# A change to a kernel

A Trainium2 kernel in Tile. Each change is traced through the code before it is run; then its result is given, and at the end why.

## The inputs

From the reference program:

~~~python
kernel_name = 'mk_gnn_ffn_d1_gnn_r8_61fc6c'
~~~

The reference program's inputs, by name, type and shape:

~~~text
x: float32 [384, 1024]
src: int32 [12288]
dst: int32 [12288]
edge_type_5: int32 [12288]
L0_gnn_edge_type_weights: float32 [4]
L0_gnn_wq: float32 [1024, 1024]
L0_gnn_bq: float32 [1024]
L0_gnn_wk: float32 [1024, 1024]
L0_gnn_bk: float32 [1024]
L0_gnn_wv: float32 [1024, 1024]
L0_gnn_bv: float32 [1024]
L0_gnn_wiq: float32 [1024, 1024]
L0_gnn_biq: float32 [1024]
L0_gnn_wik: float32 [1024, 1024]
L0_gnn_bik: float32 [1024]
L0_gnn_wiv: float32 [1024, 1024]
L0_gnn_biv: float32 [1024]
L0_gnn_wo: float32 [1024, 1024]
L0_gnn_bo: float32 [1024]
L0_ffn_w1_w: float32 [512, 1024]
L0_ffn_w1_s: float32 [512]
L0_ffn_w2_w: float32 [512, 1024]
L0_ffn_w2_s: float32 [512]
L0_ffn_h1_w: float32 [512, 512]
L0_ffn_h1_s: float32 [512]
L0_ffn_h2_w: float32 [512, 512]
L0_ffn_h2_s: float32 [512]
L0_ffn_w3_w: float32 [1024, 512]
L0_ffn_w3_s: float32 [1024]
~~~

## The kernel

This version passes the check below.

~~~python
from contextlib import ExitStack
import concourse.bass as bass
import concourse.tile as tile
from concourse import mybir
from concourse.masks import make_identity
from concourse._compat import with_exitstack
FP = mybir.dt.float32
FR = mybir.dt.float32r
BF = mybir.dt.bfloat16
HF = mybir.dt.float16
I32 = mybir.dt.int32
U16 = mybir.dt.uint16
AF = mybir.ActivationFunctionType
ALU = mybir.AluOpType
N = 384
F = 1024
FH = 512
E = 12288
H = 16
D = 64
P = 128
NT = N // P
KF = F // P
KH = FH // P
NCOL = E // P
HN = N // 2
HK = KF // 2
DEEP = 2
AHEAD = 3
CHUNK = 8
CELLS = N * N
EPS = 1e-5
FAR = 1e30
BQ, BK, BV, BIQ, BIK, W1S, W2S, H1S, H2S = 0, 8, 16, 24, 32, 40, 44, 48, 52
NVEC = 56
@with_exitstack
def gnn_ffn_kernel(ctx: ExitStack, tc: tile.TileContext, x, edges, etw, vecs, rows,
                   wq, wiq, wk, wik, wv, wiv, wo, w1, w2, h1, h2, w3, out):
    nc = tc.nc
    const = ctx.enter_context(tc.tile_pool(name="const", bufs=1))
    wpool = ctx.enter_context(tc.tile_pool(name="weights", bufs=4))
    act = ctx.enter_context(tc.tile_pool(name="act", bufs=1))
    stage = ctx.enter_context(tc.tile_pool(name="stage", bufs=2))
    small = ctx.enter_context(tc.tile_pool(name="small", bufs=4))
    ps_mm = ctx.enter_context(tc.tile_pool(name="ps_mm", bufs=2, space=bass.MemoryType.PSUM))
    engines = mybir.EngineType
    order = ctx.enter_context(ExitStack())
    order.enter_context(tc.manual_schedule(
        engines={engines.SP, engines.Activation, engines.DVE, engines.PE}))
    xs = act.tile([P, NT, F], FP, name="xs")
    for queue, c in ((nc.sync, slice(0, FH)), (nc.scalar, slice(FH, F))):
        queue.dma_start(xs[:, 0, c], x[:P, c])
    for t in (1, 2):
        nc.sync.dma_start(xs[:, t, :], x[t * P:(t + 1) * P, :])
    ed = const.tile([P, 3, NCOL], I32, name="ed")
    nc.scalar.dma_start(ed, edges)
    wt = const.tile([P, 4], FP, name="wt")
    vec = const.tile([P, NVEC], FP, name="vec")
    row = const.tile([P, 2, F], FP, name="row")
    def load_small():
        nc.sync.dma_start(vec, vecs)
        nc.sync.dma_start(wt, bass.AP(tensor=etw.tensor, offset=etw.offset, ap=[[0, P], [1, 4]]))
    def load_rows(at, first, n):
        nc.sync.dma_start(row[:, at:at + n, :], bass.AP(
            tensor=rows.tensor, offset=rows.offset + first * F, ap=[[0, P], [F, n], [1, F]]))
    def load_w(name, parts, rounded=False, between=None):
        w = wpool.tile([P, 8 * FH], FR if rounded else FP, tag="w", name=name)
        views, at = [], 0
        for src, c0, c1 in parts:
            k, n = src.shape[0] // P, c1 - c0
            v = w[:, at:at + k * n].rearrange("p (k n) -> p k n", k=k)
            queue = nc.gpsimd if rounded else nc.sync
            cuts = (0, n // 2, n) if between else (0, n)
            for a, b in zip(cuts, cuts[1:]):
                tc.keep_in_program_order(queue.dma_start(
                    v[:, :, a:b], src[:, c0 + a:c0 + b].rearrange("(k p) n -> p k n", p=P)))
                if a == 0 and between:
                    between()
            views.append(v)
            at += k * n
        return views
    ident = const.tile([P, P], FP, name="ident")
    make_identity(nc, ident)
    eps = const.tile([P, 1], FP, name="eps")
    nc.vector.memset(eps, EPS)
    ones = const.tile([P, 1], FP, name="ones")
    nc.vector.memset(ones, 1.0)
    negw = const.tile([P, 4], FP, name="negw")
    biks = const.tile([P, KF], FP, name="biks")
    nmask = const.tile([P, NT, N], FP, name="nmask")
    def statistics(t, st, i):
        nc.vector.bn_stats(st[:, i, :], xs[:, t, i * FH:(i + 1) * FH])
    def moments(t, st=None):
        if st is None:
            st = small.tile([P, 2, 6], FP, name="st")
            for i in range(2):
                statistics(t, st, i)
        mv = small.tile([P, 2], FP, name="mv")
        nc.vector.bn_aggr(mv, st.rearrange("p a b -> p (a b)"))
        sd = small.tile([P, 1], FP, name="sd")
        nc.scalar.activation(sd, mv[:, 1:2], AF.Sqrt, bias=eps, scale=1.0)
        rs = small.tile([P, 1], FP, name="rs")
        nc.vector.reciprocal(rs, sd)
        mr = small.tile([P, 1], FP, name="mr")
        nc.vector.scalar_tensor_tensor(mr, mv[:, 0:1], -1.0, rs, op0=ALU.mult, op1=ALU.mult)
        return mv, rs, mr
    def layernorm(t, xn, st=None):
        mv, rs, mr = moments(t, st)
        nc.vector.tensor_scalar(xn[:, :FH], xs[:, t, :FH], mv[:, 0:1], rs,
                                op0=ALU.subtract, op1=ALU.mult)
        nc.scalar.activation(xn[:, FH:], xs[:, t, FH:], AF.Identity, bias=mr, scale=rs)
    def matmul_T(w, src, o):
        nk = w.shape[1]
        ps = ps_mm.tile([P, 512], FP, tag="mm", name="ps")
        for k in range(nk):
            nc.tensor.matmul(ps[:, :N], lhsT=w[:, k, o * P:(o + 1) * P], rhs=src[:, k, :],
                             start=(k == 0), stop=(k == nk - 1))
        return ps[:, :N]
    def matmul_R(w, src, t):
        nk = w.shape[1]
        ps = ps_mm.tile([P, 512], FP, tag="mm", name="ps")
        for k in range(nk):
            nc.tensor.matmul(ps[:, :w.shape[2]], lhsT=src[:, k, t * P:(t + 1) * P], rhs=w[:, k, :],
                             start=(k == 0), stop=(k == nk - 1))
        return ps[:, :w.shape[2]]
    halves = lambda name, w: [(f"{name}{i}", [(w, i * FH, (i + 1) * FH)]) for i in range(2)]
    plan = (halves("wq", wq) + halves("wiq", wiq) + halves("wv", wv) + halves("wiv", wiv)
            + halves("wk", wk) + halves("wik", wik) + halves("wo", wo))
    ffn = [("w1", [(w1, 0, FH)]), ("w2", [(w2, 0, FH)]),
           ("h12", [(h1, 0, FH), (h2, 0, FH)]), ("w3", [(w3, 0, F)])]
    early = []
    queue = []
    def prefetch(between=None):
        if plan:
            queue.append(load_w(*plan.pop(0), between=between))
    prefetch(load_small)
    pieces = [(w, i) for w in (w1, w2, h1, h2, w3)
              for i in range(w.shape[0] * w.shape[1] // (P * F))]
    lows = const.tile([P, len(pieces)], FP, name="lows")
    def inspect(raws):
        for raw in raws:
            at = lows.shape[1] - len(pieces)
            w, i = pieces.pop(0)
            nc.sync.dma_start(raw, bass.AP(tensor=w.tensor, offset=w.offset + i * P * F,
                                           ap=[[F, P], [1, F]]))
            low = raw.bitcast(U16).rearrange("p (f two) -> p f two", two=2)[:, :, 0]
            nc.scalar.activation(low, low, AF.Copy, accum_out=lows[:, at:at + 1])
    q2T = act.tile([P, KF, N], FP, name="q2T")
    xT = act.tile([P, KF, N], FP, tag="xT", name="xT")
    with tc.tile_pool(name="edge", bufs=1) as ep, tc.tile_pool(name="krow", bufs=2) as krp, \
            tc.tile_pool(name="table", bufs=1, space=bass.MemoryType.DRAM) as dram:
        tab = dram.tile([CELLS + DEEP * P, 1], FP, name="tab")
        keyd = dram.tile([NCOL, P], FP, name="keyd")
        nc.gpsimd.memset(nmask, 0.0)
        for t in range(NT):
            nc.gpsimd.affine_select(nmask[:, t, :], nmask[:, t, :], pattern=[[1, N]], base=-t * P,
                                    channel_multiplier=-1, compare_op=ALU.not_equal, fill=1.0)
        jp = ep.tile([P, DEEP * P], I32, name="jp")
        nc.gpsimd.iota(jp, pattern=[[1, DEEP * P]], base=0, channel_multiplier=-1)
        spare = ep.tile([P, CHUNK], FP, name="spare")
        nc.gpsimd.iota(spare, pattern=[[0, CHUNK // DEEP], [P, DEEP]], base=CELLS,
                       channel_multiplier=1, allow_small_or_imprecise_dtypes=True)
        later = jp.bitcast(FP)
        bare = ep.tile([P, NT, N], FP, name="bare")
        edf = ep.tile([P, 2, NCOL], FP, name="edf")
        key = ep.tile([P, NCOL], FP, name="key")
        keyr = ep.tile([NCOL, P], FP, name="keyr")
        sp = ep.tile([P, 4, 4], FP, name="sp")
        sts = [small.tile([P, 2, 6], FP, name="st") for _ in range(NT)]
        mvs, sds, rss, mrs, xn = {}, {}, {}, {}, {}
        wide, narrow = slice(0, FH), slice(FH, F)
        def warm(n):
            pt = ps_up.tile([P, 4, P], FP, tag="up", name="pw")
            for i in range(n):
                nc.tensor.transpose(pt[:, i % 4, :], ident, ident)
        def deviation(t):
            mvs[t] = small.tile([P, 2], FP, name="mv")
            nc.vector.bn_aggr(mvs[t], sts[t].rearrange("p a b -> p (a b)"))
            sds[t] = small.tile([P, 1], FP, name="sd")
            nc.scalar.activation(sds[t], mvs[t][:, 1:2], AF.Sqrt, bias=eps, scale=1.0)
        def scales(t):
            rss[t] = small.tile([P, 1], FP, name="rs")
            nc.vector.reciprocal(rss[t], sds[t])
            mrs[t] = small.tile([P, 1], FP, name="mr")
            nc.vector.scalar_tensor_tensor(mrs[t], mvs[t][:, 0:1], -1.0, rss[t],
                                           op0=ALU.mult, op1=ALU.mult)
            xn[t] = stage.tile([P, F], FP, tag="stage", name="xn")
        def normal(t):
            nc.vector.tensor_scalar(xn[t][:, wide], xs[:, t, wide], mvs[t][:, 0:1], rss[t],
                                    op0=ALU.subtract, op1=ALU.mult)
            nc.scalar.activation(xn[t][:, narrow], xs[:, t, narrow], AF.Identity, bias=mrs[t],
                                 scale=rss[t])
        pts = {}
        def turned(t):
            for g in range(2):
                pts[t, g] = ps_up.tile([P, 4, P], FP, tag="up", name="pt")
                for i in range(4):
                    k = 4 * g + i
                    nc.tensor.transpose(pts[t, g][:, i, :], xn[t][:, k * P:(k + 1) * P], ident)
        def evicted(t, g, copy):
            copy(xT[:, 4 * g:4 * g + 4, t * P:(t + 1) * P], pts.pop((t, g)))
        with tc.tile_pool(name="ps_up", bufs=5, space=bass.MemoryType.PSUM) as ps_up:
            warm(24)
            statistics(0, sts[0], 0)
            statistics(0, sts[0], 1)
            deviation(0)
            statistics(1, sts[1], 0)
            scales(0)
            normal(0)
            turned(0)
            warm(10)
            statistics(1, sts[1], 1)
            deviation(1)
            evicted(0, 0, nc.scalar.copy)
            statistics(2, sts[2], 0)
            scales(1)
            normal(1)
            evicted(0, 1, nc.scalar.copy)
            turned(1)
            statistics(2, sts[2], 1)
            deviation(2)
            nc.vector.tensor_copy(edf, ed[:, 0:2, :])
            scales(2)
            normal(2)
            evicted(1, 0, nc.scalar.copy)
            nc.vector.scalar_tensor_tensor(key, edf[:, 0, :], float(N), edf[:, 1, :],
                                           op0=ALU.mult, op1=ALU.add)
            turned(2)
            kt = ps_mm.tile([P, 512], FP, tag="mm", name="kt")
            nc.tensor.transpose(kt[:NCOL, :P], key, ident)
            evicted(1, 1, nc.scalar.copy)
            evicted(2, 0, nc.vector.tensor_copy)
            evicted(2, 1, nc.scalar.copy)
            nc.vector.tensor_copy(keyr, kt[:NCOL, :P])
            nc.sync.dma_start(keyd, keyr)
        nc.vector.scalar_tensor_tensor(sp[:, 0, :], wt, -1.0, wt, op0=ALU.mult, op1=ALU.max)
        nc.scalar.activation(sp[:, 1, :], sp[:, 0, :], AF.Exp, scale=-1.0)
        nc.scalar.activation(sp[:, 2, :], sp[:, 1, :], AF.Ln, bias=1.0, scale=1.0)
        nc.vector.tensor_scalar(later, jp, 0.0, None, op0=ALU.is_gt)
        nc.vector.tensor_scalar(bare, nmask, 0.0, FAR, op0=ALU.is_equal, op1=ALU.mult)
        nc.vector.scalar_tensor_tensor(sp[:, 3, :], wt, 0.0, sp[:, 2, :], op0=ALU.max, op1=ALU.add)
        nc.vector.tensor_scalar(negw, sp[:, 3, :], -1.0, None, op0=ALU.mult)
        nc.vector.scalar_tensor_tensor(bare, nmask, negw[:, 3:4], bare, op0=ALU.mult, op1=ALU.add)
        cells = tab[:CELLS, 0].rearrange("(t p m) -> p t m", t=NT, p=P)
        cnt = ep.tile([P, NCOL], FP, name="cnt")
        cell = ep.tile([P, NCOL], I32, name="cell")
        val = ep.tile([P, NCOL], FP, name="val")
        def values():
            ty = ep.tile([P, NCOL], I32, name="ty")
            nc.vector.tensor_scalar(ty, ed[:, 2, :], 3.0, None, op0=ALU.add)
            ty3 = ep.tile([P, NCOL], I32, name="ty3")
            nc.vector.tensor_single_scalar(ty3, ty, 3, op=ALU.bitwise_and)
            for j in range(4):
                vj = ep.tile([P, NCOL], FP, tag="vj", name="vj")
                nc.vector.tensor_scalar(vj if j else val, ty3, float(j), negw[:, j:j + 1],
                                        op0=ALU.is_equal, op1=ALU.mult)
                if j:
                    nc.vector.tensor_add(val, val, vj)
        def keys(c0):
            n = min(CHUNK + DEEP - 1, NCOL - c0)
            kr = krp.tile([P, CHUNK + DEEP - 1, P], FP, tag="kr", name="kr")
            src = keyd[c0:c0 + n, :]
            nc.sync.dma_start(kr[:, :n, :], bass.AP(tensor=src.tensor, offset=src.offset,
                                                    ap=[[0, P], [P, n], [1, P]]))
            return kr.rearrange("p c j -> p (c j)")
        def targets(c0, krf):
            for j in range(CHUNK):
                c = c0 + j
                w = min(DEEP, NCOL - c) * P
                jk = krp.tile([P, DEEP * P], BF, tag="jk", name="jk")
                nc.vector.scalar_tensor_tensor(jk[:, :w], krf[:, j * P:j * P + w], key[:, c:c + 1],
                                               later[:, :w], op0=ALU.is_equal, op1=ALU.mult,
                                               accum_out=cnt[:, c:c + 1])
            s = slice(c0, c0 + CHUNK)
            lost = krp.tile([P, CHUNK], FP, tag="lost", name="lost")
            nc.vector.scalar_tensor_tensor(lost, cnt[:, s], 0.0, spare, op0=ALU.is_gt, op1=ALU.mult)
            nc.vector.tensor_tensor(cell[:, s], key[:, s], lost, op=ALU.max)
        sent = []
        def after(ins, earlier):
            tc.add_manual_dep(ins, earlier.name, mybir.DependencyInfo(
                mybir.DependencyClass.Sync, mybir.DependencyReason.DATA), reason="table")
        def scatter(c0):
            for c in range(c0, c0 + CHUNK):
                i = nc.gpsimd.indirect_dma_start(
                    out=tab, in_=val[:, c:c + 1], in_offset=None,
                    out_offset=bass.IndirectOffsetOnAxis(ap=cell[:, c:c + 1], axis=0)).ins
                for other in sent[-DEEP + 1:]:
                    tc.declare_no_dep(i, other, reason="no cell in common")
                if len(sent) >= DEEP:
                    after(i, sent[-DEEP])
                sent.append(i)
        nc.vector.tensor_scalar(biks, vec[:, BIK:BIK + KF], -0.125, None, op0=ALU.mult)
        krs = [keys(0)]
        nc.sync.dma_start(cells, bare)
        def chunk():
            c0 = len(sent)
            if c0 + CHUNK < NCOL:
                krs.append(keys(c0 + CHUNK))
            targets(c0, krs.pop(0))
            if c0 == 0:
                values()
            scatter(c0)
        def project(src, name, bias):
            dst = act.tile([P, KF, N], FP, tag="t", name=name, bufs=2)
            for half in range(2):
                (w,) = queue.pop(0)
                for i in range(4):
                    o = 4 * half + i
                    ps = matmul_T(w, src, i)
                    nc.scalar.activation(dst[:, o, :], ps, AF.Identity, bias=bias[:, o:o + 1])
                prefetch()
            return dst
        def minus(to, a, b):
            nc.vector.tensor_tensor(to, a, b, op=ALU.subtract)
        def row_sums(src, tag):
            sums = act.tile([P, 4, HK, HN], FP, tag=tag, name="sums")
            s1, s2, s3, s4 = (sums[:, i] for i in range(4))
            (a11, a12), (a21, a22) = ([src[:, k:k + HK, r:r + HN] for k in (0, HK)]
                                      for r in (0, HN))
            minus(s3, a11, a21)
            nc.vector.tensor_add(s1, a21, a22)
            minus(s2, s1, a11)
            minus(s4, a12, s2)
            return s1, s2, s3, s4
        def blocks(at=0):
            left, right = queue[at][0], queue[at + 1][0]
            return left[:, :HK, :], right[:, :HK, :], left[:, HK:, :], right[:, HK:, :]
        def third(at=0):
            b11, b12, b21, b22 = blocks(at)
            t3 = tp.tile([P, HK, FH], FP, tag="t3", name="t3")
            minus(t3, b22, b12)
            return t3
        def first():
            b11, b12, b21, b22 = blocks()
            minus(b12, b12, b11)
        def product(w, x):
            ps = [ps_st.tile([P, 2, 256], FP, tag="st", name="ps") for _ in range(2)]
            for o in range(4):
                for k in range(HK):
                    nc.tensor.matmul(ps[o // 2][:, o % 2, :HN], lhsT=w[:, k, o * P:(o + 1) * P],
                                     rhs=x[:, k, :], start=(o % 2, k) == (0, 0),
                                     stop=(o % 2, k) == (1, HK - 1))
            return [p[:, :, :HN] for p in ps]
        def project_fast(src, sums, t3, dst, bias, beside):
            b11, b12, b21, b22 = blocks()
            s1, s2, s3, s4 = sums
            a11, a12, a22 = src[:, :HK, :HN], src[:, HK:, :HN], src[:, HK:, HN:]
            c11, c12, c21, c22 = (dst[:, o:o + HK, r:r + HN] for r, o in
                                  ((0, 0), (0, HK), (HN, 0), (HN, HK)))
            def plus(to, ps, more):
                for p in range(2):
                    o = slice(2 * p, 2 * p + 2)
                    nc.vector.tensor_add(to[:, o, :], ps[p], more[:, o, :])
            def finish(to, ps, more, column):
                for o in range(4):
                    nc.vector.scalar_tensor_tensor(
                        to[:, o, :], ps[o // 2][:, o % 2, :], bias[:, column + o:column + o + 1],
                        more[:, o, :], op0=ALU.add, op1=ALU.add)
            m1 = product(b11, a11)
            for p in range(2):
                nc.scalar.copy(c11[:, 2 * p:2 * p + 2, :], m1[p])
            beside[0]()
            m7 = product(t3, s3)
            nc.vector.tensor_add(b11, b11, t3)
            beside[1]()
            m6 = product(b11, s2)
            plus(c12, m6, c11)
            plus(c21, m7, c12)
            m2 = product(b21, a12)
            beside[2]()
            finish(c11, m2, c11, 0)
            minus(b21, b21, b11)
            m5 = product(b12, s1)
            plus(c12, m5, c12)
            finish(c22, m5, c21, HK)
            beside[3]()
            finish(c12, product(b22, s4), c12, HK)
            finish(c21, product(b21, a22), c21, 0)
            for _ in range(2):
                queue.pop(0)
                prefetch()
            return dst
        nothing = lambda: None
        inputs = [*range(HK, KF), *range(HK)]
        with tc.tile_pool(name="third", bufs=1) as tp, \
                tc.tile_pool(name="ps_st", bufs=6, space=bass.MemoryType.PSUM) as ps_st:
            prefetch()
            chunk()
            prefetch()
            chunk()
            prefetch()
            sums_x = row_sums(xT, "k2T")
            chunk()
            load_rows(0, 0, 2)
            qT = project(xT, "qT", vec[:, BQ:])
            t3 = third()
            first()
            chunk()
            sums_q = row_sums(qT, "v2")
            t3s = []
            project_fast(qT, sums_q, t3, q2T, vec[:, BIQ:],
                         [nothing, chunk, chunk, lambda: t3s.append(third(2))])
            vT = act.tile([P, KF, N], FP, tag="t", name="vT", bufs=2)
            project_fast(xT, sums_x, t3s[0], vT, vec[:, BV:], [first, chunk, chunk, chunk])
            v2 = act.tile([P, NT, F], FP, tag="v2", name="v2")
            for half in range(2):
                (w,) = queue.pop(0)
                c = slice(half * FH, (half + 1) * FH)
                for t in range(NT):
                    ps = ps_st.tile([P, 512], FP, tag="st", name="ps")
                    for k in inputs:
                        nc.tensor.matmul(ps, lhsT=vT[:, k, t * P:(t + 1) * P], rhs=w[:, k, :],
                                         start=k == inputs[0], stop=k == inputs[-1])
                    nc.vector.tensor_add(v2[:, t, c], ps, row[:, 0, c])
                prefetch()
                for _ in range(2 - half):
                    chunk()
                if half == 0:
                    t3 = third(1)
            load_rows(0, 2, 1)
            read = nc.gpsimd.dma_start(nmask, cells).ins
            for i in sent[-DEEP:]:
                after(read, i)
            for t in range(NT):
                tc.keep_in_program_order(
                    nc.gpsimd.tensor_add(xs[:, t, :], xs[:, t, :], row[:, 1, :]))
            kT = act.tile([P, KF, N], FP, tag="t", name="kT", bufs=2)
            project_fast(xT, sums_x, t3, kT, vec[:, BK:], [first, nothing, nothing, nothing])
    wik = [queue.pop(0)[0] for _ in range(2)]
    wos = [queue.pop(0)[0] for _ in range(2)]
    aT = act.tile([P, KF, N], FP, tag="xT", name="aT")
    k2T = act.tile([P, KF, N], FP, tag="k2T", name="k2T")
    ps_ff = ctx.enter_context(tc.tile_pool(name="ps_ff", bufs=4, space=bass.MemoryType.PSUM))
    def bank(name="ps"):
        return ps_ff.tile([P, 512], FP, tag="ff", name=name)
    def out_steps(ps, t, half, k0, k1):
        for k in range(k0, k1):
            nc.tensor.matmul(ps, lhsT=aT[:, k, t * P:(t + 1) * P], rhs=wos[half][:, k, :],
                             start=k == 0, stop=k == KF - 1)
        return k1
    def inspect_more(trio, n=0):
        if trio:
            raw = act.tile([P, NT, F], FP, tag="t", name="raw", bufs=2)
            inspect([raw[:, i, :] for i in range(NT)])
        inspect([stage.tile([P, F], FP, tag="stage", name="raw") for _ in range(n)])
    with tc.tile_pool(name="attn", bufs=1) as ap, \
            tc.tile_pool(name="ps_pt", bufs=2, space=bass.MemoryType.PSUM) as ps_pt:
        pTs = [act.tile([P, KF, N], FP, tag="t", name="pTa", bufs=2),
               ap.tile([P, 2 * NT, N], FP, name="pTb")]
        es, dens = {}, {}
        def project_k2():
            for o in range(KF):
                ps = ps_mm.tile([P, 512], FP, tag="mm", name="ps")
                for k in inputs:
                    nc.tensor.matmul(ps[:, :N], lhsT=wik[o // 4][:, k, o % 4 * P:(o % 4 + 1) * P],
                                     rhs=kT[:, k, :], start=k == inputs[0], stop=k == inputs[-1])
                    if k == inputs[-1]:
                        nc.scalar.activation(k2T[:, o, :], ps[:, :N], AF.Identity,
                                             bias=biks[:, o:o + 1], scale=-0.125)
                        if o % 4 == 3:
                            early.append(load_w(*ffn[o // 4], rounded=True))
                    yield
        def scores(u):
            pair, t = divmod(u, NT)
            out = []
            for j in range(2):
                sc = bank("sc")
                r = slice(j * D, (j + 1) * D)
                nc.tensor.matmul(sc[:, :N], lhsT=q2T[r, pair, t * P:(t + 1) * P],
                                 rhs=k2T[r, pair, :], start=True, stop=True)
                out.append(sc)
            return out
        def exponentials(u, scs):
            t = u % NT
            es[u] = []
            dens[u] = small.tile([P, 2], FP, name="den")
            for j, sc in enumerate(scs):
                e = ap.tile([P, N], FP, tag="e", name="e", bufs=9)
                lo = small.tile([P, 1], FP, name="lo")
                nc.vector.tensor_tensor_reduce(e, sc[:, :N], nmask[:, t, :], 1.0, 3e38,
                                               op0=ALU.add, op1=ALU.min, accum_out=lo)
                nc.scalar.activation(e, e, AF.Exp, bias=lo, scale=-1.0,
                                     accum_out=dens[u][:, j:j + 1])
                es[u].append(e)
        def normalised(u):
            rd = small.tile([P, 2], FP, name="rd")
            nc.vector.reciprocal(rd, dens.pop(u))
            for j, e in enumerate(es[u]):
                nc.vector.tensor_scalar(e, e, rd[:, j:j + 1], None, op0=ALU.mult)
        def transposed(u):
            pair, t = divmod(u, NT)
            out = []
            for j, e in enumerate(es.pop(u)):
                pt = ps_pt.tile([P, NT, P], FP, tag="pt", name="pp")
                for m in range(NT):
                    nc.tensor.transpose(pt[:, m, :], e[:, m * P:(m + 1) * P], ident)
                out.append((pTs[pair % 2][:, j * NT:(j + 1) * NT, t * P:(t + 1) * P], pt))
            return out
        def weighted(pair):
            av = ps_mm.tile([P, 512], FP, tag="mm", name="av")
            for m in range(NT):
                for j in range(2):
                    h = 2 * pair + j
                    nc.tensor.matmul(av[j * D:(j + 1) * D, :N], lhsT=v2[:, m, h * D:(h + 1) * D],
                                     rhs=pTs[pair % 2][:, j * NT + m, :],
                                     start=(m == 0), stop=(m == NT - 1))
            nc.scalar.copy(aT[:, pair, :], av[:, :N])
        units = H // 2 * NT
        slots = [[0], *([u, u + 1] for u in range(1, units - 1, 2)), [units - 1]]
        loaded = small.tile([P, 1], FP, name="loaded")
        nc.scalar.activation(loaded, eps, AF.Exp)
        k2 = project_k2()
        done, pairs, left = 0, 0, (KF - AHEAD) * KF
        for _ in range(AHEAD * KF):
            next(k2)
        begun = []
        for s, new in enumerate(slots):
            old = slots[s - 1] if s else []
            scs = [scores(u) for u in new]
            for u, sc in zip(new, scs):
                exponentials(u, sc)
            if s >= 2 and max(slots[s - 2]) >= NT * pairs + NT - 1:
                weighted(pairs)
                pairs += 1
            for i in range(2):
                if i < len(old):
                    pt = transposed(old[i])
                    nc.vector.tensor_copy(*pt[0])
                    nc.scalar.copy(*pt[1])
                if i < len(new):
                    normalised(new[i])
                if i == 0:
                    share = min(7 + -(-(left - 7) * s // (len(slots) - 3)), left) - done
                    for _ in range(share):
                        next(k2)
                    done += share
                    if s >= len(slots) - 2:
                        if not begun:
                            begun.append((bank(), 0))
                        ps, k = begun.pop()
                        begun.append((ps, out_steps(ps, 0, 0, k, k + 3)))
            if s in (1, 3, 5, 7, 9, 10):
                inspect_more(False, 1)
        out_steps(begun[0][0], 0, 0, KF - 2, KF - 1)
        begun = [(begun[0][0], KF - 1), (bank(), KF - 1)]
        out_steps(begun[1][0], 0, 1, 0, KF - 2)
        pt = transposed(units - 1)
        nc.scalar.copy(*pt[0])
        nc.vector.tensor_copy(*pt[1])
        out_steps(begun[1][0], 0, 1, KF - 2, KF - 1)
        begun.append((bank(), 4))
        out_steps(begun[2][0], 1, 0, 0, 4)
        weighted(pairs)
        out_steps(begun[2][0], 1, 0, 4, KF - 1)
        begun[2] = (begun[2][0], KF - 1)
    ps_out = ctx.enter_context(tc.tile_pool(name="ps_out", bufs=2, space=bass.MemoryType.PSUM))
    xn = act.tile([P, NT, F], FP, tag="v2", name="xn")
    x2 = [act.tile([P, KF, N], FR, tag=tag, name="x2") for tag in ("q2T", "k2T")]
    def remainder(lo, full, hi):
        nc.vector.tensor_tensor(lo, full, hi.bitcast(FP), op=ALU.subtract)
    def transpose_x2(t):
        for g in range(2):
            pt = ps_out.tile([P, 4, P], FP, tag="out", name="pt")
            for i in range(4):
                k = 4 * g + i
                nc.tensor.transpose(pt[:, i, :], xn[:, t, k * P:(k + 1) * P], ident)
            hi, lo = (x[:, 4 * g:4 * g + 4, t * P:(t + 1) * P] for x in x2)
            nc.scalar.copy(hi, pt)
            remainder(lo, pt, hi)
    def multiply_out(t, half):
        ps, k = begun.pop(0) if begun else (bank(), 0)
        out_steps(ps, t, half, k, KF)
        return ps
    def add_out(ps, t, half, st):
        c = slice(half * FH, (half + 1) * FH)
        nc.vector.tensor_add(xs[:, t, c], ps, xs[:, t, c])
        statistics(t, st, half)
    inspect_more(True)
    for t in range(NT):
        st = small.tile([P, 2, 6], FP, name="st")
        add_out(multiply_out(t, 0), t, 0, st)
        if t == 2:
            fl = ps_mm.tile([P, 512], FP, tag="mm", name="fl")
            nc.tensor.matmul(fl[:1, :1], lhsT=any_low, rhs=ones, start=True, stop=True)
            flag = const.tile([1, 1], I32, name="flag")
            nc.vector.tensor_copy(flag, fl[:1, :1])
            transpose_x2(1)
        ps = multiply_out(t, 1)
        if t == 2:
            low_bits = nc.values_load(flag[0:1, 0:1], min_val=0, max_val=P)
        add_out(ps, t, 1, st)
        layernorm(t, xn[:, t, :], st)
        if t == 0:
            inspect_more(True, 1)
        elif t == 1:
            transpose_x2(0)
            inspect_more(True)
            assert not pieces
            any_low = small.tile([P, 1], FP, name="any_low")
            nc.vector.tensor_reduce(any_low, lows, axis=mybir.AxisListType.X, op=ALU.max)
            nc.vector.tensor_scalar(any_low, any_low, 1.0, None, op0=ALU.min)
    def rest(fast):
        parts = range(2 if fast else 1)
        def mm_T(ps, todo, o, rows):
            for n, (w, x, k) in enumerate(todo):
                nc.tensor.matmul(ps[:, rows], lhsT=w[:, k, o * P:(o + 1) * P], rhs=x[:, k, rows],
                                 start=n == 0, stop=n == len(todo) - 1)
        def products(w, src):
            return [(w, src[i], k) for i in parts for k in range(w.shape[1])]
        def accumulate(groups, nk):
            for k in range(nk):
                for ps, operands in groups:
                    for i in parts:
                        l, r = operands(i, k)
                        nc.tensor.matmul(ps, lhsT=l, rhs=r, start=(i, k) == (0, 0),
                                         stop=(i, k) == (len(parts) - 1, nk - 1))
        taken = []
        def bank():
            taken.append(len(taken) % 3)
            if taken[-1] == 2:
                return ps_mm.tile([P, 512], FP, tag="mm", name="ps")
            return ps_ff.tile([P, 512], FP, tag="ff", name="ps")
        if not fast:
            plan.extend(ffn)
            for _ in ffn:
                prefetch()
            (w1s,), (w2s,), h12, (w3s,) = [queue.pop(0) for _ in ffn]
            transpose_x2(NT - 1)
            x2T = [act.tile([P, KF, N], FP, tag="xT", name="x2T")]
            nc.vector.tensor_add(x2T[0], x2[0].bitcast(FP), x2[1].bitcast(FP))
        else:
            (w1s,), (w2s,) = early
            h12, (w3s,) = [load_w(*p, rounded=True) for p in ffn[2:]]
            x2T = x2
        def hidden():
            a = act.tile([P, KF, N], FR if fast else FP, tag="t", name="g", bufs=2)
            return [a[:, i * KH:(i + 1) * KH, :] for i in parts]
        g = hidden()
        order_ff = [(o, w) for o in range(KH) for w in (w1s, w2s)]
        ahead = {}
        if fast:
            two, one = slice(0, 2 * P), slice(2 * P, N)
            for n, (o, w) in enumerate(order_ff[:3]):
                if n == 2:
                    transpose_x2(NT - 1)
                ahead[o, id(w)] = bank()
                mm_T(ahead[o, id(w)], products(w, x2T), o, two)
        for o in range(KH):
            ps = []
            for w in (w1s, w2s):
                p = ahead.get((o, id(w)))
                if p is None:
                    p = bank()
                    mm_T(p, products(w, x2T), o, slice(0, N))
                else:
                    mm_T(p, products(w, x2T), o, one)
                ps.append(p[:, :N])
            sl = stage.tile([P, N], FP, tag="sl", name="sl")
            nc.scalar.activation(sl, ps[0], AF.Silu, scale=vec[:, W1S + o:W1S + o + 1])
            full = stage.tile([P, N], FP, tag="gf", name="gf") if fast else g[0][:, o, :]
            nc.vector.scalar_tensor_tensor(full, ps[1], vec[:, W2S + o:W2S + o + 1], sl,
                                           op0=ALU.mult, op1=ALU.mult)
            if fast:
                nc.scalar.copy(g[0][:, o, :], full)
                remainder(g[1][:, o, :], full, g[0][:, o, :])
        loaded = small.tile([P, 1], FP, name="loaded")
        nc.scalar.activation(loaded, eps, AF.Gelu)
        for w, s in zip(h12, (H1S, H2S)):
            g2 = hidden()
            for some in (range(3), range(3, KH)):
                ps = [(bank()[:, :N], lambda i, k, o=o: (w[:, k, o * P:(o + 1) * P], g[i][:, k, :]))
                      for o in some]
                accumulate(ps, KH)
                for o, (p, _) in zip(some, ps):
                    full = stage.tile([P, N], FP, tag="gf", name="gf") if fast else g2[0][:, o, :]
                    nc.scalar.activation(full, p, AF.Gelu, scale=vec[:, s + o:s + o + 1])
                    if fast:
                        nc.vector.tensor_copy(g2[0][:, o, :], full)
                        remainder(g2[1][:, o, :], full, g2[0][:, o, :])
            g = g2
        y = act.tile([P, NT, F], FP, tag="t", name="y", bufs=2)
        half = FH // 2
        ends = [(t, a, a + FH) for t in range(NT) for a in (0, FH)][:-1]
        ends += [(NT - 1, FH, FH + half), (NT - 1, FH + half, F)]
        for some in (ends[:3], *([e] for e in ends[3:])):
            ps = [(bank()[:, :b - a], lambda i, k, t=t, a=a, b=b: (
                g[i][:, k, t * P:(t + 1) * P], w3s[:, k, a:b])) for t, a, b in some]
            accumulate(ps, KH)
            for (t, a, b), (p, _) in zip(some, ps):
                nc.vector.tensor_mul(y[:, t, a:b], p, row[:, 0, a:b])
                nc.vector.tensor_add(y[:, t, a:b], y[:, t, a:b], xs[:, t, a:b])
                nc.sync.dma_start(out[t * P:(t + 1) * P, a:b], y[:, t, a:b])
    with tc.If(low_bits == 0, preferred_fallthrough_block=True) as exact:
        rest(True)
    with exact.Else():
        rest(False)
    order.close()
def kernel(**inputs):
    import numpy as np
    import concourse.bacc as bacc
    from concourse.bass_utils import run_bass_kernel_spmd
    a = {k: np.asarray(v) for k, v in inputs.items()}
    g = lambda n: a["L0_gnn_" + n]
    f = lambda n: a["L0_ffn_" + n]
    T = lambda w: np.ascontiguousarray(w.T)
    col = lambda v: v.reshape(-1, P).T
    ins = {
        "x": np.ascontiguousarray(a["x"]),
        "edges": np.ascontiguousarray(np.stack(
            [a[n].reshape(NCOL, P).T for n in ("src", "dst", "edge_type_5")], axis=1)),
        "etw": np.ascontiguousarray(g("edge_type_weights")),
        "vecs": np.ascontiguousarray(np.concatenate(
            [col(g(n)) for n in ("bq", "bk", "bv", "biq", "bik")]
            + [col(f(n)) for n in ("w1_s", "w2_s", "h1_s", "h2_s")], axis=1)),
        "rows": np.ascontiguousarray(np.stack([g("biv"), g("bo"), f("w3_s")])),
        **{n: T(g(n)) for n in ("wq", "wiq", "wk", "wik", "wv", "wiv", "wo")},
        **{n: T(f(n + "_w")) for n in ("w1", "w2", "h1", "h2", "w3")},
    }
    nc = bacc.Bacc("TRN2", target_bir_lowering=False, num_devices=1)
    args = [nc.dram_tensor(f"in_{n}", v.shape, mybir.dt.from_np(v.dtype), kind="ExternalInput").ap()
            for n, v in ins.items()]
    out = nc.dram_tensor("out", (N, F), FP, kind="ExternalOutput").ap()
    with tile.TileContext(nc) as tc:
        gnn_ffn_kernel(tc, *args, out)
    r = run_bass_kernel_spmd(nc, [{f"in_{n}": v for n, v in ins.items()}], core_ids=[0])
    return r.results[0]["out"]
~~~

## The check

Each version is built for the chip and then run in the instruction-level simulator with its race detector on. The run must end, and the outputs must be finite and agree with the reference within bounds. A version can fail by a data race, a semaphore race, a deadlock, NaN or inf, wrong values, a read of memory that it has not written, or a refusal by the build. The simulator fills memory that was never written with NaN and refuses most reads of bytes that still belong to an earlier tile. Tile gives a tile its slot at its first write; tiles of one tag take their slots in the order in which the code first writes them, while other ready work may be reordered; a deadlock over slots is found when the kernel is built.

## Change 1, to the kernel above

~~~diff
--- before.py
+++ after.py
@@ -25,14 +25,15 @@
 NCOL = E // P
 HN = N // 2
 HK = KF // 2
-DEEP = 2
+DEEP = 3
+FRONT = 32
 AHEAD = 3
 CHUNK = 8
 CELLS = N * N
 EPS = 1e-5
 FAR = 1e30
-BQ, BK, BV, BIQ, BIK, W1S, W2S, H1S, H2S = 0, 8, 16, 24, 32, 40, 44, 48, 52
-NVEC = 56
+BQ, BK, BV, BIQ, BIK, BIV, W1S, W2S, H1S, H2S = 0, 8, 16, 24, 32, 40, 48, 52, 56, 60
+NVEC = 64
 @with_exitstack
 def gnn_ffn_kernel(ctx: ExitStack, tc: tile.TileContext, x, edges, etw, vecs, rows,
                    wq, wiq, wk, wik, wv, wiv, wo, w1, w2, h1, h2, w3, out):
@@ -60,9 +61,9 @@
     def load_small():
         nc.sync.dma_start(vec, vecs)
         nc.sync.dma_start(wt, bass.AP(tensor=etw.tensor, offset=etw.offset, ap=[[0, P], [1, 4]]))
-    def load_rows(at, first, n):
-        nc.sync.dma_start(row[:, at:at + n, :], bass.AP(
-            tensor=rows.tensor, offset=rows.offset + first * F, ap=[[0, P], [F, n], [1, F]]))
+    def load_rows():
+        nc.sync.dma_start(row, bass.AP(tensor=rows.tensor, offset=rows.offset,
+                                       ap=[[0, P], [F, 2], [1, F]]))
     def load_w(name, parts, rounded=False, between=None):
         w = wpool.tile([P, 8 * FH], FR if rounded else FP, tag="w", name=name)
         views, at = [], 0
@@ -149,7 +150,7 @@
     xT = act.tile([P, KF, N], FP, tag="xT", name="xT")
     with tc.tile_pool(name="edge", bufs=1) as ep, tc.tile_pool(name="krow", bufs=2) as krp, \
             tc.tile_pool(name="table", bufs=1, space=bass.MemoryType.DRAM) as dram:
-        tab = dram.tile([CELLS + DEEP * P, 1], FP, name="tab")
+        tab = dram.tile([CELLS + CHUNK * P, 1], FP, name="tab")
         keyd = dram.tile([NCOL, P], FP, name="keyd")
         nc.gpsimd.memset(nmask, 0.0)
         for t in range(NT):
@@ -158,8 +159,8 @@
         jp = ep.tile([P, DEEP * P], I32, name="jp")
         nc.gpsimd.iota(jp, pattern=[[1, DEEP * P]], base=0, channel_multiplier=-1)
         spare = ep.tile([P, CHUNK], FP, name="spare")
-        nc.gpsimd.iota(spare, pattern=[[0, CHUNK // DEEP], [P, DEEP]], base=CELLS,
-                       channel_multiplier=1, allow_small_or_imprecise_dtypes=True)
+        nc.gpsimd.iota(spare, pattern=[[P, CHUNK]], base=CELLS, channel_multiplier=1,
+                       allow_small_or_imprecise_dtypes=True)
         later = jp.bitcast(FP)
         bare = ep.tile([P, NT, N], FP, name="bare")
         edf = ep.tile([P, 2, NCOL], FP, name="edf")
@@ -263,10 +264,12 @@
             nc.sync.dma_start(kr[:, :n, :], bass.AP(tensor=src.tensor, offset=src.offset,
                                                     ap=[[0, P], [P, n], [1, P]]))
             return kr.rearrange("p c j -> p (c j)")
+        def flight(c):
+            return DEEP if c < FRONT else DEEP - 1
         def targets(c0, krf):
             for j in range(CHUNK):
                 c = c0 + j
-                w = min(DEEP, NCOL - c) * P
+                w = min(flight(c + DEEP - 1), NCOL - c) * P
                 jk = krp.tile([P, DEEP * P], BF, tag="jk", name="jk")
                 nc.vector.scalar_tensor_tensor(jk[:, :w], krf[:, j * P:j * P + w], key[:, c:c + 1],
                                                later[:, :w], op0=ALU.is_equal, op1=ALU.mult,
@@ -284,10 +287,10 @@
                 i = nc.gpsimd.indirect_dma_start(
                     out=tab, in_=val[:, c:c + 1], in_offset=None,
                     out_offset=bass.IndirectOffsetOnAxis(ap=cell[:, c:c + 1], axis=0)).ins
-                for other in sent[-DEEP + 1:]:
-                    tc.declare_no_dep(i, other, reason="no cell in common")
-                if len(sent) >= DEEP:
-                    after(i, sent[-DEEP])
+                for other in sent:
+                    tc.declare_no_dep(i, other, reason="no cell in common or waited for")
+                for other in sent[max(c - DEEP, 0):max(c - flight(c) + 1, 0)]:
+                    after(i, other)
                 sent.append(i)
         nc.vector.tensor_scalar(biks, vec[:, BIK:BIK + KF], -0.125, None, op0=ALU.mult)
         krs = [keys(0)]
@@ -312,11 +315,12 @@
             return dst
         def minus(to, a, b):
             nc.vector.tensor_tensor(to, a, b, op=ALU.subtract)
-        def row_sums(src, tag):
-            sums = act.tile([P, 4, HK, HN], FP, tag=tag, name="sums")
+        def quarters(src, n):
+            return [src[:, k:k + HK, r:r + n] for r in (0, n) for k in (0, HK)]
+        def row_sums(src, n, **place):
+            sums = act.tile([P, 4, HK, n], FP, name="sums", **place)
             s1, s2, s3, s4 = (sums[:, i] for i in range(4))
-            (a11, a12), (a21, a22) = ([src[:, k:k + HK, r:r + HN] for k in (0, HK)]
-                                      for r in (0, HN))
+            a11, a12, a21, a22 = quarters(src, n)
             minus(s3, a11, a21)
             nc.vector.tensor_add(s1, a21, a22)
             minus(s2, s1, a11)
@@ -344,7 +348,7 @@
         def project_fast(src, sums, t3, dst, bias, beside):
             b11, b12, b21, b22 = blocks()
             s1, s2, s3, s4 = sums
-            a11, a12, a22 = src[:, :HK, :HN], src[:, HK:, :HN], src[:, HK:, HN:]
+            a11, a12, a21, a22 = quarters(src, HN)
             c11, c12, c21, c22 = (dst[:, o:o + HK, r:r + HN] for r, o in
                                   ((0, 0), (0, HK), (HN, 0), (HN, HK)))
             def plus(to, ps, more):
@@ -389,43 +393,65 @@
             prefetch()
             chunk()
             prefetch()
-            sums_x = row_sums(xT, "k2T")
+            sums_x = row_sums(xT, HN, tag="k2T")
             chunk()
-            load_rows(0, 0, 2)
+            load_rows()
             qT = project(xT, "qT", vec[:, BQ:])
             t3 = third()
             first()
             chunk()
-            sums_q = row_sums(qT, "v2")
+            sums_q = row_sums(qT, HN, tag="v2")
             t3s = []
             project_fast(qT, sums_q, t3, q2T, vec[:, BIQ:],
-                         [nothing, chunk, chunk, lambda: t3s.append(third(2))])
+                         [chunk, chunk, chunk, lambda: t3s.append(third(2))])
             vT = act.tile([P, KF, N], FP, tag="t", name="vT", bufs=2)
-            project_fast(xT, sums_x, t3s[0], vT, vec[:, BV:], [first, chunk, chunk, chunk])
+            project_fast(xT, sums_x, t3s.pop(), vT, vec[:, BV:],
+                         [first, chunk, chunk, lambda: (t3s.append(third(2)), chunk())])
             v2 = act.tile([P, NT, F], FP, tag="v2", name="v2")
-            for half in range(2):
-                (w,) = queue.pop(0)
-                c = slice(half * FH, (half + 1) * FH)
-                for t in range(NT):
-                    ps = ps_st.tile([P, 512], FP, tag="st", name="ps")
-                    for k in inputs:
-                        nc.tensor.matmul(ps, lhsT=vT[:, k, t * P:(t + 1) * P], rhs=w[:, k, :],
-                                         start=k == inputs[0], stop=k == inputs[-1])
-                    nc.vector.tensor_add(v2[:, t, c], ps, row[:, 0, c])
+            (a11, a12, a21, a22), (b11, b12, b21, b22) = quarters(vT, P), blocks()
+            c11, c12, c21, c22 = (v2[:, t, c:c + FH] for t in (0, 1) for c in (0, FH))
+            def product_R(steps):
+                ps = ps_st.tile([P, 512], FP, tag="st", name="ps")
+                for i, (x, w) in enumerate(steps):
+                    nc.tensor.matmul(ps, lhsT=x, rhs=w, start=i == 0, stop=i == len(steps) - 1)
+                return ps
+            def block(x, w):
+                return product_R([(x[:, k, :], w[:, k, :]) for k in range(HK)])
+            def last_tile(half):
+                return product_R([(vT[:, k, 2 * P:], queue[half][0][:, k, :]) for k in inputs])
+            def add(to, ps, more):
+                nc.vector.tensor_add(to, ps, more)
+            t3 = t3s.pop()
+            nc.scalar.copy(c11, block(a11, b11))
+            s1, s2, s3, s4 = row_sums(vT, P, tag="t", bufs=2)
+            nc.scalar.copy(v2[:, 2, :FH], last_tile(0))
+            chunk()
+            nc.vector.tensor_add(b11, b11, t3)
+            nc.scalar.copy(v2[:, 2, FH:], last_tile(1))
+            chunk()
+            minus(b12, b22, b11)
+            m7 = block(s3, t3)
+            m6 = block(s2, b11)
+            m2 = block(a12, b21)
+            add(c12, m6, c11)
+            add(c21, m7, c12)
+            add(c11, m2, c11)
+            minus(b21, b21, b11)
+            m5 = block(s1, b12)
+            add(c12, m5, c12)
+            add(c22, m5, c21)
+            t3 = third(2)
+            add(c12, block(s4, b22), c12)
+            add(c21, block(a22, b21), c21)
+            for _ in range(2):
+                queue.pop(0)
                 prefetch()
-                for _ in range(2 - half):
-                    chunk()
-                if half == 0:
-                    t3 = third(1)
-            load_rows(0, 2, 1)
             read = nc.gpsimd.dma_start(nmask, cells).ins
             for i in sent[-DEEP:]:
                 after(read, i)
-            for t in range(NT):
-                tc.keep_in_program_order(
-                    nc.gpsimd.tensor_add(xs[:, t, :], xs[:, t, :], row[:, 1, :]))
+            biased = lambda t: lambda: nc.vector.tensor_add(xs[:, t, :], xs[:, t, :], row[:, 0, :])
             kT = act.tile([P, KF, N], FP, tag="t", name="kT", bufs=2)
-            project_fast(xT, sums_x, t3, kT, vec[:, BK:], [first, nothing, nothing, nothing])
+            project_fast(xT, sums_x, t3, kT, vec[:, BK:], [first, *(biased(t) for t in range(NT))])
     wik = [queue.pop(0)[0] for _ in range(2)]
     wos = [queue.pop(0)[0] for _ in range(2)]
     aT = act.tile([P, KF, N], FP, tag="xT", name="aT")
@@ -504,7 +530,8 @@
                     nc.tensor.matmul(av[j * D:(j + 1) * D, :N], lhsT=v2[:, m, h * D:(h + 1) * D],
                                      rhs=pTs[pair % 2][:, j * NT + m, :],
                                      start=(m == 0), stop=(m == NT - 1))
-            nc.scalar.copy(aT[:, pair, :], av[:, :N])
+            nc.scalar.activation(aT[:, pair, :], av[:, :N], AF.Identity,
+                                 bias=vec[:, BIV + pair:BIV + pair + 1])
         units = H // 2 * NT
         slots = [[0], *([u, u + 1] for u in range(1, units - 1, 2)), [units - 1]]
         loaded = small.tile([P, 1], FP, name="loaded")
@@ -687,7 +714,7 @@
                 g[i][:, k, t * P:(t + 1) * P], w3s[:, k, a:b])) for t, a, b in some]
             accumulate(ps, KH)
             for (t, a, b), (p, _) in zip(some, ps):
-                nc.vector.tensor_mul(y[:, t, a:b], p, row[:, 0, a:b])
+                nc.vector.tensor_mul(y[:, t, a:b], p, row[:, 1, a:b])
                 nc.vector.tensor_add(y[:, t, a:b], y[:, t, a:b], xs[:, t, a:b])
                 nc.sync.dma_start(out[t * P:(t + 1) * P, a:b], y[:, t, a:b])
     with tc.If(low_bits == 0, preferred_fallthrough_block=True) as exact:
@@ -710,9 +737,9 @@
             [a[n].reshape(NCOL, P).T for n in ("src", "dst", "edge_type_5")], axis=1)),
         "etw": np.ascontiguousarray(g("edge_type_weights")),
         "vecs": np.ascontiguousarray(np.concatenate(
-            [col(g(n)) for n in ("bq", "bk", "bv", "biq", "bik")]
+            [col(g(n)) for n in ("bq", "bk", "bv", "biq", "bik", "biv")]
             + [col(f(n)) for n in ("w1_s", "w2_s", "h1_s", "h2_s")], axis=1)),
-        "rows": np.ascontiguousarray(np.stack([g("biv"), g("bo"), f("w3_s")])),
+        "rows": np.ascontiguousarray(np.stack([g("bo"), f("w3_s")])),
         **{n: T(g(n)) for n in ("wq", "wiq", "wk", "wik", "wv", "wiv", "wo")},
         **{n: T(f(n + "_w")) for n in ("w1", "w2", "h1", "h2", "w3")},
     }
~~~

### Trace

1. The hunks, in order.
- Constants: `DEEP` 2 to 3, new `FRONT = 32`, `BIV` at column 40, `NVEC = 64`.
- `load_rows` loads both rows of `row` once.
- `tab` grows to `CELLS + CHUNK * P` rows; `spare` gets one column of cells per chunk column; `jp` and `jk` widen to 384, `kr` to 10 rows.
- `flight(c)` sets the compare width in `targets` and the dependencies in `scatter`.
- `quarters` and `row_sums(src, n, **place)` generalise the sums.
- Main block: new `beside` lists, a seven-product `v2` through tag "st", `sums` in tag "t", `xs` bias moved to VectorE.
- `weighted` adds `biv` at eviction; the final scale reads `row[:, 1]`; host arrays are repacked.

2. Layouts. Five 8-column vectors end at 40, `biv` fills 40..47, four 4-column scales fill 48..63, matching `NVEC = 64`. `rows` is (`bo`, `w3_s`): `biased` reads row 0, the final `tensor_mul` row 1. `normalised` makes each attention row sum to 1, so adding `biv` after the weighting equals adding it to `v2`. Partition p of `aT[:, pair]` is feature `pair*128 + p`, the layout of `col`.

3. Chunk count. 96/8 = 12 are needed. Four come before the first `project_fast`, three in it, three in the second (`chunk, chunk`, lambda), two in the `v2` block: 12. `spare` peaks at `CELLS + 7*128 + 127`, the last row of `tab`. `keys(88)` has n = 8, and column 95 has w = 128, reading `krf[896:1024]`, within the loaded rows. Column 7 with w = 384 ends at 1280 = 10*128.

4. Does the duplicate window cover every pair in flight? Column c compares `flight(c + 2)` columns: three for c < 30, two from 30 on. Explicit waits, `sent[max(c-3,0):max(c-flight(c)+1,0)]`:
- c = 0, 1, 2: empty.
- c = 3: `sent[0:1]`; c = 31: `sent[28:29]`.
- c = 32: `sent[29:31]`; c = 95: `sent[92:94]`.
Scatter 31 flies with 29 and 30; column 29 covers 29..31 and column 30 covers 30..31. Scatter 32 flies with 31 only, and column 31 covers 31..32. Losers within a window go to `spare` column `c % 8`, distinct for neighbours; reuse at c + 8 lies behind the chain of waits. Scatter against scatter closes.

5. The removed lines. Before, `declare_no_dep` covered only `sent[-1:]`; now it covers `for other in sent`. Is every older scatter still ordered? Below 32 the chains run c, c-3, c-6, so scatter c has no explicit wait for c-4 of its own. Scatter c-1 waited for c-4 before it was issued, and the Trainium skill, "DMA: Bandwidth & Descriptors", states that semaphore waits happen on the issuing sequencer before dispatch. This orders c after c-4 only if c-1 is issued before c on the GpSimd queue. That queue is absent from `manual_schedule`. Scatter c-1 waits for c-4, scatter c for c-3, and nothing printed pins their issue order, since `scatter` has no `keep_in_program_order`. If scatter 5 (needing 2) issued before scatter 4 (needing 1), then 5 would not follow 4's wait for 1, and 1 and 5 are outside each other's window. The code writes them in ascending order, so this stays a possibility only.

6. Who orders the scatters after `nc.sync.dma_start(cells, bare)`? It precedes scatter 0 and is not in `sent`, so no declaration removes that edge for scatters 0, 1 or 2. The final `read` waits for `sent[-3:]`, 93..95; 95 waited for 92 and 93, and the chain continues down to 29 and 30 at c = 32, with 31 reached from 33. All three early chains are covered.

7. Algebra of the `v2` block. With t3 = b22−b12, `b11` becomes b11+b22−b12, the form `project_fast` uses for m6. `minus(b12, b22, b11)` gives b12−b11, the value `first` yields. Then c12 = m6+m1, c21 = m7+c12, c11 = m2+m1, c12 += m5, c22 = m5+c21, c12 += s4·b22, c21 += a22·(b21−b11'), identical to `project_fast`. `last_tile(0)` reads the original `b11` before its overwrite, and `last_tile(1)` precedes `minus(b12, ...)`. Each `product_R` output is [128, 512] fp32, one bank, one group. Each add has one PSUM input.

8. Tag "t3", one slot. `third(2)` in the second `project_fast` is written at `beside[3]`, after m7, the only later reader being the add into `b11`, already issued. Its weights: the queue holds wv0, wv1, wiv0, wiv1, so `third(2)` is wiv. In the `v2` block the queue is wiv0, wiv1, wk0, wk1, so `third(2)` is wk; the old `t3` was last read by `m7 = block(s3, t3)`, earlier in the code. The wk loads take the wv slots, freed by products at the end of the second `project_fast`, which wait on no later instruction.

9. Tag "t", two slots. Order: `qT`, `vT`, `sums` (8 KiB, under the 12 KiB slot), `kT`, `pTa`. `sums` takes the slot of `qT`, long released. `kT` needs a release of `vT` or `sums`; their last readers are `block(a22, b21)` and `block(s4, b22)`, both ahead on TensorE. `pTa` takes the other slot while `kT` lives, and later `raw` tiles follow as before. `v2` is first written at `c11`, after `sums_q` is dead.

10. Tag "st", six slots. m7, m6, m2 and m5 are each consumed by adds that depend on nothing later. The chunks between depend on `keys` DMAs on SP; `kr` has two slots, and `keys(c0+8)` waits for the targets of the chunk before, earlier on VectorE. No cycle forms.

11. Space. `kr` grows 512 B twice, `jp` 512 B, `jk` 256 B twice, `vec` 32 B: about 2 KiB. The standing total in this phase: weights 64 KiB; `act` xs, q2T, xT, k2T, v2 and two "t" slots 84 KiB; stage 8+3+3 = 14 KiB; const about 13 KiB besides `ed` 1.1 KiB and small vectors, near 15; t3 8; edge about 10; krow 11.6; small about 1.4. The sum is near 207.5 KiB against about 208. In bytes: 65536 + 86016 + 14336 + const (1152+32+256+8192+512+5×32+4608+64 ≈ 14976) + 8192 + edge (1536+32+4608+768+384+512+64+6×384 = 10208) + krow (10240+1536+64 = 11840) + small (about 1400) = 212504. The Trainium skill, "SBUF — State Buffer", gives about 208 KiB = 212992, leaving under 500 B. The padding and the exact limit are not printed, so the fit is narrow and unconfirmed.

12. `biased(t)` writes `xs` after its early readers and before `add_out`; `row` is written by `load_rows()` well before.

13. Weighing. No fault is certain. The algebra, indices, chunk count and slots close. Two risks remain: a space margin of about 500 B, met first at the build, and the scatters stripped of tracked edges. The riskiest access is the scatter into `tab`, closed by `after(i, other)` together with ascending issue on one queue. The forecast is a narrow pass, with a build refusal or a race on `tab` as the alternatives.

Verdict before the run: it passes the check (chance of passing: 57 in 100).

### Result

The version failed with a data race.

~~~text
RaceCondition: Single-core race (core 0)
WRITE(tab_113) without proper synchronization with prior op WRITE(tab_113) that updates DMASW0_49 to 16, but this WRITE only waited on DMASW0_49 >= 0. Both are SDMA packets (numbered per (queue, engine) ring, over the whole run, in the order their producers registered them): prior is packet #0 on SWDGE queue 0 (qPoolDynamic) engine 8; current is packet #3 on SWDGE queue 0 (qPoolDynamic) engine 0: different SDMA engines of one queue, and nothing but a waited semaphore orders packets across engines. Remedy: wait the earlier DMA's semaphore before issuing the later one, or keep every packet of on [cut]
Prior Instruction I-319 :  PL DMACopy wait:S[DVE_49]>=50 out=[dt.float32@tab_113_set:[[1, 148480], [1, 1]]] in=[dt.float32@val_268_set:[[96, 128], [1, 1]], dt.int32@cell_267_set:[[96, 128], [1, 1]], R[Pool_last_index_317]] queue=qPoolDynamic mode=Copy oob_is_err=True cce_op=AluOpType.bypass single_packet=False ant_dge_precooked=False  update:S[DMASW0_49]+=16
Current Instruction I-328 :  PL DMACopy out=[dt.float32@tab_113_set:[[1, 148480], [1, 1]]] in=[dt.float32@val_268_set+3:[[96, 128], [1, 1]], dt.int32@cell_267_set+3:[[96, 128], [1, 1]], R[Pool_last_index_326]] queue=qPoolDynamic mode=Copy oob_is_err=True cce_op=AluOpType.bypass single_packet=False ant_dge_precooked=False  update:S[DMASW3_49]+=16
~~~

## Trying a fix

The prior write, I-319, is scatter 0 (`val_268` at offset 0, increments DMASW0_49). The current one, I-328, is scatter 3 (`val_268+3`); it prints no wait, and the message says it waited only on DMASW0_49 >= 0. The message is cut after its remedy begins. At c = 3, `flight(3)` is 3, so `sent[0:1]` is handed to `after`. The changed loop `for other in sent` has just named the same pair in `declare_no_dep`. Before the change these two sets were disjoint: `sent[-1:]` declared, `sent[-2]` waited for. Likely the declaration cancels the manual edge as well. Columns 0..2 do not compare with column 3, so a shared cell is possible. A repair can declare only scatters still allowed in flight; changing the declaration keeps depth and windows.

~~~diff
--- before.py
+++ after.py
@@ -288,6 +288,6 @@
                     out=tab, in_=val[:, c:c + 1], in_offset=None,
                     out_offset=bass.IndirectOffsetOnAxis(ap=cell[:, c:c + 1], axis=0)).ins
-                for other in sent:
-                    tc.declare_no_dep(i, other, reason="no cell in common or waited for")
+                for other in sent[max(c - flight(c) + 1, 0):]:
+                    tc.declare_no_dep(i, other, reason="no cell in common")
                 for other in sent[max(c - DEEP, 0):max(c - flight(c) + 1, 0)]:
                     after(i, other)
~~~

Scatter 3 now declares 1 and 2 and waits for 0; scatter 32 declares only 31 and waits for 29 and 30. The declared and waited sets no longer meet, and older pairs keep any tracked edge, as in the passing version. Every declared pair lies inside the compare window. Space is unchanged and the build already passed. The remaining risk is a later fault in the new `v2` block or its tolerance, hidden by this early race. Chance of passing: 86 in 100.

The patched version passed the check.

The run confirms that the race came from scatters declared independent and also awaited, in simulation only, as the patched version was not run on a chip. The patch cures it and keeps the three-deep flight and the windows. It gives up only the declarations for scatters outside the flight. "Columns 0..2 do not compare with column 3" is false: columns 1 and 2 do, with `w` = 384; only column 0 stops at column 2.

## Why change 1 failed

A declaration of independence prevails over a manual edge for the same pair, so the declared set and the awaited set must not meet. This precedence is read from the first run's missing wait. The pass shows that narrowing the declaration restores the order; it does not show whether the manual edge or the tracked edge gives it, since the declaration had covered the pair for both.

A chip would likely be harmed too (not run). The Trainium skill, "DMA: Bandwidth & Descriptors", states that nothing but the completion semaphore orders DMAs across the 16 engines. An earlier duplicate edge's value could land last in `tab`.

The trace in hindsight. Step 5 saw the line, "now it covers `for other in sent`", but then asked only about pairs such as c and c-4 and about issue order. It assumed that `after(i, other)` still holds for a pair just passed to `declare_no_dep`. Setting step 4's "c = 3: `sent[0:1]`" beside the declared list `sent[0:3]` shows scatter 0 in both.

The following rest on waits that the declaration had cancelled:
- Step 4: "Scatter against scatter closes" and "behind the chain of waits".
- Step 5: "Scatter c-1 waited for c-4 before it was issued" and "Scatter c-1 waits for c-4, scatter c for c-3".
- Step 6: the chain back from 95.
- Step 13: "closed by `after(i, other)`".

The reordering worry of step 5 was not the fault: the pair that raced, 0 and 3, was meant to have a direct wait. The patched version likely lacks that worry as well, since scatters outside the flight are no longer declared independent. Step 11's 212504 bytes recounts correctly; the patched version has the same tiles and was built.

To carry over. When a change widens the set given to `tc.declare_no_dep`, list for the first loop trips the pairs it names and the pairs given a manual edge with `add_manual_dep`. A pair in both lists cannot be counted as ordered by that edge; here its wait was not emitted.
